# A change to a kernel

A Trainium2 kernel in raw Bass. Each change is traced through the code before it is run; then its result is given, and at the end why.

## The inputs

The reference program's inputs, by name, type and shape:

~~~text
L0_attn_a_x: float32 [1, 2048, 128]
L0_attn_a_Wq: float32 [128, 128]
L0_attn_a_Wk: float32 [128, 128]
L0_attn_a_Wv: float32 [128, 128]
L0_attn_b_Wq: float32 [128, 128]
L0_attn_b_bq: float32 [128]
L0_attn_b_Wk: float32 [128, 128]
L0_attn_b_bk: float32 [128]
L0_attn_b_Wv: float32 [128, 128]
L0_attn_b_bv: float32 [128]
L0_attn_b_Wp: float32 [128, 128]
L0_attn_b_bp: float32 [128]
L0_ffn_Wr: float32 [128, 8]
L0_ffn_br: float32 [8]
L0_ffn_W1: float32 [8, 128, 512]
L0_ffn_b1: float32 [8, 512]
L0_ffn_W2: float32 [8, 512, 128]
L0_ffn_b2: float32 [8, 128]
L1_attn_a_in_proj_w: float32 [512, 128]
L1_attn_a_conv_w: float32 [256, 1, 4]
L1_attn_a_conv_b: float32 [256]
L1_attn_a_x_proj_w: float32 [64, 256]
L1_attn_a_dt_proj_w: float32 [256, 64]
L1_attn_a_dt_proj_b: float32 [256]
L1_attn_a_A_log: float32 [256]
L1_attn_a_D: float32 [256]
L1_attn_a_out_proj_w: float32 [128, 256]
L1_attn_b_W_DQ: float32 [128, 32]
L1_attn_b_b_DQ: float32 [32]
L1_attn_b_W_UQ: float32 [32, 1024]
L1_attn_b_b_UQ: float32 [1024]
L1_attn_b_W_DKV: float32 [128, 32]
L1_attn_b_b_DKV: float32 [32]
L1_attn_b_W_UK: float32 [32, 1024]
L1_attn_b_b_UK: float32 [1024]
L1_attn_b_W_UV: float32 [32, 1024]
L1_attn_b_b_UV: float32 [1024]
L1_attn_b_W_QR: float32 [32, 256]
L1_attn_b_b_QR: float32 [256]
L1_attn_b_W_KR: float32 [128, 32]
L1_attn_b_b_KR: float32 [32]
L1_attn_b_W_O: float32 [1024, 128]
L1_attn_b_b_O: float32 [128]
L1_ffn_kernel: float32 [128, 128]
L1_ffn_bias: float32 [128]
L1_ffn_a: float32 [128, 16]
L1_ffn_b: float32 [16, 128]
L2_attn_a_W_in: float32 [128, 512]
L2_attn_a_conv_w: float32 [256, 1, 3]
L2_attn_a_conv_b: float32 [256]
L2_attn_a_W_B: float32 [256, 16]
L2_attn_a_W_C: float32 [256, 16]
L2_attn_a_A: float32 [16]
L2_attn_a_D: float32 [256]
L2_attn_a_W_out: float32 [256, 128]
L2_attn_b_wq: float32 [16, 128, 8]
L2_attn_b_bq: float32 [16, 1, 8]
L2_attn_b_wk: float32 [16, 128, 8]
L2_attn_b_bk: float32 [16, 1, 8]
L2_attn_b_wv: float32 [16, 128, 8]
L2_attn_b_bv: float32 [16, 1, 8]
L2_attn_b_wo: float32 [128, 128]
L2_attn_b_bo: float32 [128]
L2_ffn_wi: float32 [512, 128]
L2_ffn_bi: float32 [512]
L2_ffn_wo: float32 [128, 512]
L2_ffn_bo: float32 [128]
L2_ffn_lora_A: float32 [8, 16, 128]
L2_ffn_lora_B: float32 [8, 512, 16]
L2_ffn_gate_w: float32 [8, 128]
L2_ffn_gate_b: float32 [8]
L3_attn_a_Wq: float32 [128, 128]
L3_attn_a_Wk: float32 [128, 128]
L3_attn_a_Wv: float32 [128, 128]
L3_attn_a_Wkl: float32 [128, 128]
L3_attn_a_Wvl: float32 [128, 128]
L3_attn_a_haar_Wk: float32 [4, 8, 8]
L3_attn_a_haar_Wv: float32 [4, 8, 8]
L3_attn_a_haar_scale: float32 [4]
L3_attn_a_Wg: float32 [128, 256]
L3_attn_a_bg: float32 [128]
L3_attn_a_Wgo: float32 [1, 128]
L3_attn_a_bgo: float32 [1]
L3_attn_a_Wo: float32 [128, 128]
L3_attn_a_bo: float32 [128]
L3_attn_b_w_qkv: float32 [128, 384]
L3_attn_b_w_out: float32 [128, 128]
L3_attn_b_b_out: float32 [128]
L3_attn_b_mask_logits: float32 [5]
L3_ffn_gate_w: float32 [128, 8]
L3_ffn_gate_b: float32 [8]
L3_ffn_w1: float32 [8, 128, 512]
L3_ffn_b1: float32 [8, 512]
L3_ffn_w2: float32 [8, 512, 128]
L3_ffn_b2: float32 [8, 128]
~~~

## The kernel

This version passes the check below. Parts that the changes do not touch are left out, as marked.

~~~python
from contextlib import ExitStack
import numpy as np
import concourse.bass as bass
from concourse import mybir
F32 = mybir.dt.float32
BF16 = mybir.dt.bfloat16
ACT = mybir.ActivationFunctionType
ALU = mybir.AluOpType
AX = mybir.AxisListType
P = 128
T = 2048
D = 128
NT = T // P
CW = 512
NC = T // CW
# ... lines 16 to 18 left out
def chunk(c):
    return slice(c * CW, (c + 1) * CW)
# ... lines 21 to 23 left out
    def __init__(self, eng, sem, base=0, at=0):
        self.eng, self.sem, self.base, self.n = eng, sem, base, at
    def link(self, ins):
        ins.then_inc(self.sem, 1)
        self.n += 1
        self.eng.wait_ge(self.sem, self.n + self.base)
class Stage:
# ... lines 31 to 37 left out
    def sem(self, name):
        return self.nc.alloc_semaphore(f"{self.name}_{name}")
    def sb(self, name, shape, dt=F32):
        return self.stack.enter_context(self.nc.sbuf_tensor(f"{self.name}_{name}", shape, dt))
    def ps(self, name, shape, dt=F32):
        return self.stack.enter_context(self.nc.psum_tensor(f"{self.name}_{name}", shape, dt))
# ... lines 44 to 47 left out
    def __init__(self, rows, rest, jobs, Vt, Wv, bv=None, turned=None, task=None):
        self.rows, self.rest, self.jobs, self.turned, self.Vt, self.Wv, self.bv, self.task = rows, rest, jobs, turned, Vt, Wv, bv, task
def residual_and_norm(g, pairs=None, bias=None, routed=False, first=False, jobs=(), jobs_ready=None, tables_in=None, heads=None, router=None, tokens=None):
    last = g.last
    nc, X, yT, nT, ident = g.nc, g.X, g.yT, g.nT, g.ident
    HALF = CW // 2
    with Stage(g, "norm") as st:
# ... lines 55 to 61 left out
        XB = 2 if tokens is None else NC
# ... lines 63 to 66 left out
        xn_ready, fwd_ready, nT_ready, dve_done = (st.sem(n) for n in ("xn_ready", "fwd_ready", "nT_ready", "dve_done"))
# ... lines 68 to 214 left out
                def add(n):
                    ps, c, half = pieces[n]
                    at = chunk(c) if half is None else slice(half * HALF, (half + 1) * HALF)
                    if routed:
                        dve.wait_ge(y_added, n + 1)
                        dve.tensor_tensor(X[:, at], X[:, at], g.y2[:, at], ALU.add).then_inc(x_ready, 1)
                        return
                    dve.wait_ge(back_ready, n + 1)
                    if bias is not None:
                        dve.wait_ge(biased, c + 1)
                    dve.tensor_tensor(X[:, at], X[:, at], ps[:, 0:at.stop - at.start], ALU.add).then_inc(x_ready, 1)
# ... lines 226 to 477 left out
        v_ready, ones_ready, dve_done = st.sem("v_ready"), st.sem("ones_ready"), st.sem("dve_done")
# ... lines 479 to 495 left out
E_N = 8
# ... lines 497 to 499 left out
def split3(ch, dve, parts, value, rest):
    ch.link(dve.tensor_copy(parts[0], value))
    ch.link(dve.tensor_tensor(rest, value, parts[0], ALU.subtract))
    ch.link(dve.tensor_copy(parts[1], rest))
    ch.link(dve.tensor_tensor(rest, rest, parts[1], ALU.subtract))
    ch.link(dve.tensor_copy(parts[2], rest))
def pick_two(ch, dve, v, eq, cm, picks):
    for n, (sel, m, order) in enumerate(picks):
# ... lines 508 to 532 left out
        order = W["expert_order"].rearrange("p (t e) -> p t e", e=E_N)
        aps = [st.ps(f"aps{i}", [P, CW]) for i in range(2)]
        a_ready, a_copied = st.sem("a_ready"), st.sem("a_copied")
        dve_done, act_in, act_out = (st.sem(n) for n in ("dve_done", "act_in", "act_out"))
# ... lines 537 to 577 left out
    at = result_rows(n)
# ... lines 579 to 584 left out
def routed_experts(g, probability, name, b2):
    nc, W, v, X = g.nc, g.W, g.logits, g.X
    tokens, results = g.scratch["tokens"], g.scratch["results"]
    S, PICKS = SLOT_TILES, 2 * NT
    QUARTERS, PARTS = 4, 3
    PQ = PICKS // QUARTERS
    WB, XB, YB, AHEAD = 3, 10, 12, 8
# ... lines 592 to 595 left out
    with Stage(g, "routed") as st:
# ... lines 597 to 599 left out
        sums, table, gate_table = hps[0], hps[3], yps[1]
# ... lines 601 to 606 left out
        shares, share_rest = st.sb("shares", [P, 2, NT]), st.sb("share_rest", [P, PICKS])
# ... lines 608 to 614 left out
        slot = st.sb("slot", [P, PICKS])
        slot_i = st.sb("slot_i", [P, 3, PICKS], I32)
        place = st.sb("place", [P, 2, PICKS])
# ... lines 618 to 640 left out
        order = W["expert_order"].rearrange("p (t e) -> p t e", e=E_N)
# ... lines 642 to 899 left out
HIGH = P // 2
# ... lines 901 to 903 left out
ROW = DH + 1
# ... lines 905 to 915 left out
        for j, c, place in tiles:
# ... lines 917 to 983 left out
def load_queries(g, eng, h, a, q_rows, arrived, halves=(0, 1)):
    part = g.scratch["q_parts"][a:a + 1, h * DH:(h + 1) * DH, :]
    n, at = 3 - a, (0, 3, 5)[a] * DH
    for low in (HIGH * x for x in halves):
        eng.dma_start(q_rows[low + at:low + at + n * DH, :], part.to_broadcast([n, DH, T])).then_inc(arrived, 16)
def load_keys(g, eng, h, a, k_rows, arrived, halves=(0, 1)):
    n, at = 3 - a, (0, 3, 5)[a] * DH
    for low in (HIGH * x for x in halves):
# ... lines 992 to 1003 left out
def head_loop(g, Vt, attnT, rows, causal):
    nc = g.nc
    groups, S = exp_steps(causal)
# ... lines 1007 to 1010 left out
    U = len(units)
    SB, PS = 3, 12
    AHEAD = 7 if causal else 8
# ... lines 1014 to 1025 left out
    with Stage(g, "heads") as st:
        sps = [st.ps(f"sps{i}", [P, CW]) for i in range(SB)]
        mps = [st.ps(f"mps{i}", [P, 2 * CW]) for i in range(2)]
        ops = st.ps("ops", [P, CW])
        pslot = [st.sb(f"p{i}", [P, CW]) for i in range(PS)]
        osb = [st.sb(f"osb{i}", [P, CW]) for i in range(2)]
# ... lines 1032 to 1037 left out
        mx = [st.sb(f"mx{i}", [P, NT, 2]) for i in range(2)]
        m, mrest = st.sb("m", [P, NT]), st.sb("mrest", [P, NT])
        mparts = st.sb("mparts", [P, 3, NT], BF16)
        mT = [st.sb(f"mT{i}", [3 * NT, P], BF16) for i in range(2)]
        m_in = [st.sem(f"m_in{i}") for i in range(SETS)]
        o_out = [st.sem(f"o_out{i}") for i in range(2)]
# ... lines 1044 to 1062 left out
        with nc.Block() as block:
# ... lines 1064 to 1123 left out
            def _(pe):
                def max_pass(xs):
                    for x in xs:
# ... lines 1127 to 1132 left out
                        for b in range(0, w, CW):
                            n = min(CW, w - b)
                            low = HIGH if b and h else 0
# ... lines 1136 to 1151 left out
                def scores(h, n, j, c, off, _place):
# ... lines 1153 to 1161 left out
                    for low in range(0, P if diag else 0, QUAD):
                        ins = pe.matmul(sps[e % SB][low:low + QUAD, 0:P], g.ident_bf[:, low:low + QUAD], g.mask_k[:], start=False, stop=True,
                                        tile_position=(0, low))
                    ins.then_inc(sc_ready, 1)
                def product(h, s):
# ... lines 1167 to 1174 left out
                    for n, j, c, off, place in groups[s]:
# ... lines 1176 to 1181 left out
                        else:
                            ins = pe.matmul(ops[row:row + ROW, off:CW], Vt[:, j, h, :], p, start=(s == 0), stop=(causal or s == NG - 1),
                                            tile_position=(0, row), skip_group_check=causal)
# ... lines 1185 to 1217 left out
            def _(act):
# ... lines 1219 to 1237 left out
                for h in range(HEADS):
                    for group in groups:
                        for n, _j, _c, off, _place in group:
                            e, x = entry(h, n), h * S + n
                            act.wait_ge(sc_ready, e + 1)
                            if x >= PS:
                                old_h, old_n = divmod(x - PS, S)
# ... lines 1245 to 1290 left out
def plain_attention(g):
    W, ready = g.W, g.loaded["L2b"]
    with ExitStack() as mem:
        Vt = mem.enter_context(g.nc.sbuf_tensor("L2b_v", [P, NT, HEADS, ROW], F32))
# ... lines 1295 to 1301 left out
        head_loop(g, Vt, attnT, rows, causal=False)
        residual_and_norm(g, [(attnT, W["L2b_wo"])], W["L2b_bo"], router=(W["L2f_gw"], W["L2f_gb"], g.loaded["L2f"]))
def rotary_attention(g):
    nc, W, ready = g.nc, g.W, g.loaded["L0b"]
    with ExitStack() as mem:
        Vt = mem.enter_context(nc.sbuf_tensor("L0b_v", [P, NT, HEADS, ROW], F32))
# ... lines 1308 to 1326 left out
        head_loop(g, Vt, attnT, rows, causal=True)
        residual_and_norm(g, [(attnT, W["L0b_Wp"])], W["L0b_bp"], router=(W["L0f_Wr"], W["L0f_br"], g.loaded["L0f"]), tokens=g.scratch["tokens"])
N_FREQ = DH // 2 + 1
def filtered_attention(g):
    nc, W, ready = g.nc, g.W, g.loaded["L3b"]
    with ExitStack() as mem:
        Vt = mem.enter_context(nc.sbuf_tensor("L3b_v", [P, NT, HEADS, ROW], F32))
        rows = HeadRows(mem.enter_context(Stage(g, "head_rows")), SETS, TWICE, g.minus[0:3, :], True)
        with ExitStack() as inner:
            qT = inner.enter_context(nc.sbuf_tensor("L3b_qT", [P, T], F32))
            kT = inner.enter_context(nc.sbuf_tensor("L3b_kT", [P, T], F32))
            with Stage(g, "filter") as st:
                basis, filt, mask = st.sb("basis", [P, N_FREQ, P]), st.sb("filt", [P, P]), st.sb("mask", [P, N_FREQ])
                filtered = [st.sb(f"filtered_{n}", [P, P]) for n in "qk"]
                basis_in, mask_ready, done, multiplied, kept = (st.sem(n) for n in ("basis_in", "mask_ready", "done", "multiplied", "kept"))
# ... lines 1342 to 1373 left out
        head_loop(g, Vt, attnT, rows, causal=False)
# ... lines 1375 to 1593 left out
def quantized_linear(g):
    nc, W, ready = g.nc, g.W, g.loaded["L1f"]
    if not g.l1f_made:
        g.l1f_made = True
        with Stage(g, "quantize") as st:
# ... lines 1599 to 1601 left out
            rows_ready, turned, top_ready, spread, done = (st.sem(n) for n in ("rows_ready", "turned", "top_ready", "spread", "done"))
            with nc.Block() as block:
# ... lines 1604 to 1612 left out
                def _(dve):
                    ch = Chain(dve, done)
                    dve.wait_ge(ready, 16)
                    dve.tensor_reduce(rowmax[:], W["L1f_kernel"], AX.X, ALU.max, apply_absolute_value=True).then_inc(rows_ready, 1)
                    dve.wait_ge(turned, 1)
                    dve.tensor_reduce(top[:], ps[:], AX.X, ALU.max).then_inc(top_ready, 1)
# ... lines 1619 to 1729 left out
def lora_experts(g):
    nc, nT, yT, W, ready = g.nc, g.nT, g.yT, g.W, g.loaded["L2f"]
    BANKS, UNITS = 4, NC * NF
    with ExitStack() as stages:
# ... lines 1734 to 1737 left out
        st = stages.enter_context(Stage(g, "lora"))
        eps, vps = st.ps("eps", [P, CW]), st.ps("vps", [P, CW])
        ops = [st.ps(f"ops{i}", [P, CW]) for i in range(2)]
# ... lines 1741 to 1748 left out
        with nc.Block() as block:
            @block.tensor
            def _(pe):
# ... lines 1752 to 1761 left out
                def base(u):
# ... lines 1763 to 1807 left out
            def _(act):
# ... lines 1809 to 1811 left out
                def relu(u, which, there, done):
# ... lines 1813 to 1816 left out
                    act.activation(hr[which][u % 2][:], hps[u % BANKS][:], ACT.Relu, bias=W["L2f_bi"][:, f:f + 1]).then_inc(done, 1)
# ... lines 1818 to 1851 left out
MLA_H, DC, DK = 8, 32, 128
MLA_SCALE = 1.0 / float(np.sqrt(DK + DC))
KC = 2 * DC
TRIPLE = 3 * DC
def latent_attention(g):
    nc, W, ready, nT = g.nc, g.W, g.loaded["L1b"], g.nT
    with Stage(g, "mla_mem") as mem:
        keys = mem.sb("keys", [P, T])
        Vt = mem.sb("Vt", [P, NT, 64])
# ... lines 1861 to 1865 left out
        with Stage(g, "mla_loop_mem") as lm:
            kh = [lm.sb(f"kh{i}", [P, T]) for i in range(3)]
# ... lines 1868 to 1874 left out
            with Stage(g, "mla_prep") as st:
# ... lines 1876 to 1886 left out
                with nc.Block() as block:
                    @block.tensor
                    def _(pe):
# ... lines 1890 to 1897 left out
                        for h in range(MLA_H):
                            q = 32 * (h % 4)
                            pe.matmul(bps[h // 4][q:q + 32, :], uv[:, h, :], wo[:, h, :], start=True, stop=True,
                                      tile_position=(0, q))
# ... lines 1902 to 1905 left out
                    def _(pool):
# ... lines 1907 to 1910 left out
                        for c in range(NC):
                            r = slice(DC * c, DC * (c + 1))
                            pool.tensor_copy(queries[r, :], cq[r, chunk(c)]).then_inc(copied, 1)
                    @block.vector
                    def _(dve):
# ... lines 1916 to 1919 left out
                        dve.memset(Vt[:, :, DC:2 * DC], 1.0)
                        dve.memset(rough_q[TRIPLE:TRIPLE + 3, :], 1.0)
                        dve.wait_ge(g_ready, 1)
                        for low in (0, KC):
                            for out, value in copies(slice(low, low + DC), gps[low:low + DC, :, :]):
                                dve.tensor_copy(out, value)
                        for c in range(2):
                            at = slice(2 * CW * c, 2 * CW * (c + 1))
                            dve.wait_ge(rounded, c + 1)
                            dve.tensor_tensor(rough_q[KC:TRIPLE, at], cq[KC:TRIPLE, at], rough_q[KC:TRIPLE, at], ALU.subtract)
                        dve.wait_ge(v_ready, 1)
                        dve.tensor_tensor(Vt[:, :, 0:DC], vps[:], W["L1b_bkv"].unsqueeze(1).to_broadcast([P, NT, DC]), ALU.add)
# ... lines 1932 to 1938 left out
                    def _(act):
                        for low in (DC, KC + DC):
                            for out, value in copies(slice(low, low + DC), rope[low:low + DC]):
                                act.activation(out, value, ACT.Identity)
                        for c in range(2):
                            at = slice(2 * CW * c, 2 * CW * (c + 1))
                            act.activation(rough_q[0:TRIPLE, at], cq[0:TRIPLE, at], ACT.Identity).then_inc(rounded, 1)
# ... lines 1946 to 1950 left out
                        act.activation(g.decay[:], g.decay[:], ACT.Exp, scale=-1.0).then_inc(on_act, 1)
            latent_head_loop(g, kh, queries, rough_q, q_side, minus, keys, maps, tilt, Vt, pc)
        residual_and_norm(g, [(pc[0], Bm[:, 0, :]), (pc[1], Bm[:, 1, :])], ybias[:])
def latent_head_loop(g, kh, queries, rough_q, q_side, minus, keys, maps, tilt, Vt, pc):
    nc = g.nc
    S = NT * 2
# ... lines 1957 to 1969 stand in the diff
    with Stage(g, "latent_heads") as st:
        ring = [st.ps(f"ring{i}", [P, 2 * CW]) for i in range(RING)]
        ops = st.ps("ops", [P, CW])
        misc = st.ps("misc", [P, CW])
        tps = misc[:, 0:P // 2].bitcast(BF16)
        tilt_rows = misc[:].bitcast(BF16)
        rough_k = [st.sb(f"rough_k{i}", [P, T], BF16) for i in range(2)]
# ... lines 1977 to 2019 stand in the diff
        passes = [("keys", 0, 0), ("keys", 0, 1)] + [("max", 0, u) for u in range(4)] + [("keys", 1, 0), ("keys", 1, 1)]
        passes += [("max", 0, u) for u in range(4, U)] + [("max", 1, u) for u in range(AHEAD)]
        for h in range(MLA_H):
            for p in range(S):
                passes.append(("score", h, p))
                if p % 2:
                    passes += [("max", *unit) for q in (p - 1, p) for unit in maxima_at(h, q)]
                if h + 2 < MLA_H and p in MAKE:
                    passes.append(("keys", h + 2, MAKE.index(p)))
        place = {which: n for n, which in enumerate(passes)}
        def pair_of(which):
            return ring[place[which] % RING]
        def bank(which, x):
# ... lines 2033 to 2052 stand in the diff
                def store(sp, h):
# ... lines 2054 to 2060 stand in the diff
                load_tilt(0)
                load_tilt(1)
                for h in range(MLA_H):
                    sp.wait_ge(m_copied, h + 1)
                    for c in range(NC):
                        for a in range(3):
                            at = a * NT + TPC * c
                            sp.dma_start(q_side[h % 2][DC * c + a:DC * c + a + 1, :], mT[h % 2][at:at + TPC, :]).then_inc(m_in[h % 2], 16)
                    if h + 2 < MLA_H:
                        sp.wait_ge(sc_ready, 2 * S * h + 1)
                        load_tilt(h + 2)
                    if h:
                        store(sp, h - 1)
                store(sp, MLA_H - 1)
# ... lines 2075 to 2087 stand in the diff
                    wait_for_banks(pe, ("keys", h, pair))
                    for x in range(2):
                        half = slice(KC * x, KC * (x + 1))
                        pe.matmul(bank(("keys", h, pair), x), maps[half, h, :], keys[half, chunk(2 * pair + x)], start=True, stop=True).then_inc(k_ready, 1)
                def max_pair(h, u):
                    i, pair = u % NT, u // NT
                    if i == 0:
                        pe.wait_ge(k_rest, 2 * h + pair + 1)
                    if u == 0:
                        pe.wait_ge(tilt_in[h % 2], 16 * (h // 2 + 1))
                    wait_for_banks(pe, ("max", h, u))
                    for x in range(2):
                        ins = pe.matmul(bank(("max", h, u), x), rough_q[0:K_ROWS, tile(i)], rough_k[h % 2][0:K_ROWS, chunk(2 * pair + x)],
                                        start=True, stop=True)
                    ins.then_inc(mx_ready, 1)
# ... lines 2103 to 2109 stand in the diff
                        pe.wait_ge(m_in[h % 2], 16 * 3 * NC * (h // 2 + 1))
                        pe.wait_ge(k_copied, 2 * h + 2)
                    wait_for_banks(pe, ("score", h, p))
                    for x in range(2):
                        c = 2 * (p % 2) + x
                        r = slice(DC * c, DC * (c + 1))
                        pe.matmul(bank(("score", h, p), x), kh[h % 3][r, tile(p // 2)], queries[r, :], start=True, stop=False,
                                  tile_position=(DC * c, 0))
                    for x in range(2):
                        c = 2 * (p % 2) + x
                        r = slice(DC * c, DC * (c + 1))
                        pe.matmul(bank(("score", h, p), x), minus[r, :], q_side[h % 2][r, :], start=False, stop=True,
                                  tile_position=(DC * c, 0)).then_inc(sc_ready, 1)
                def product(h, j):
# ... lines 2124 to 2150 stand in the diff
                for t in range(NT):
                    ins = pe.matmul(ops[:, 8 * t:8 * (t + 1)], keys[0:KC, tile(t)], tilt[0:KC, :], start=True, stop=True)
                ins.then_inc(tilt_ready, 1)
                pe.wait_ge(tilt_split, 1)
                for h in range(MLA_H):
                    ins = pe.transpose(tilt_rows[0:PARTS, h * P:(h + 1) * P], tilt_parts[:, h].rearrange("p a t -> p (a t)"), g.ident_bf[:])
                ins.then_inc(tilt_turned, 1)
                for u in range(4):
                    max_pair(0, u)
                for pair in range(2):
                    make_keys(1, pair)
                for u in range(4, U):
                    max_pair(0, u)
                for u in range(AHEAD // 2):
                    max_pair(1, u)
                pe.wait_ge(tilt_copied, 1)
                turn_max(0)
                for u in range(AHEAD // 2, AHEAD):
                    max_pair(1, u)
                pe.wait_ge(tilt_scaled, 1)
                for h in range(MLA_H):
                    for p in range(S):
                        scores(h, p)
                        if p % 2:
                            for unit in maxima_at(h, p - 1):
                                max_pair(*unit)
                            if p > 1:
                                product(h, p // 2 - 1)
                            elif h:
                                product(h - 1, NT - 1)
                            for unit in maxima_at(h, p):
# ... lines 2182 to 2188 stand in the diff
                product(LASTH, NT - 1)
                denominators(LASTH)
            @block.scalar
            def _(act):
# ... lines 2193 to 2201 stand in the diff
                        act.wait_ge(m_in[h % 2], 16 * 3 * NC * (h // 2))
                    act.activation(mT[h % 2][:], tps, ACT.Identity).then_inc(m_copied, 1)
                def take_product(h):
# ... lines 2205 to 2211 stand in the diff
                act.activation(tiltT[:], tilt_rows[0:PARTS, :].rearrange("p (h q) -> p h q", q=P), ACT.Identity).then_inc(tilt_copied, 1)
                act.activation(tilt_bias[:], ops[:, 0:MLA_H * NT].rearrange("p (t h) -> p h t", h=MLA_H), ACT.Identity, scale=MLA_SCALE).then_inc(tilt_scaled, 1)
                for pair in range(2):
                    take_keys(1, pair)
                copy_max(0)
                act.wait_ge(tilt_scaled, 1)
                for h in range(MLA_H):
                    for p in range(S):
                        n = S * h + p
                        act.wait_ge(sc_ready, 2 * n + 2)
                        if n >= SLOTS:
                            old_h, old_p = (n - SLOTS) // S, (n - SLOTS) % S
                            act.wait_ge(pv_done, NT * old_h + old_p // 2 + 1)
                            taken(act, old_p, old_h)
                        act.activation(slot(p, h)[:], pair_of(("score", h, p))[:], ACT.Exp, scale=MLA_SCALE,
                                       bias=tilt_bias[:, h, p // 2:p // 2 + 1]).then_inc(ex_done, 1)
                        if h and p == 1:
# ... lines 2229 to 2244 stand in the diff
                LINKS = 6
                def split_tilt():
                    dve.wait_ge(tilt_ready, 1)
                    value = ops[:, 0:MLA_H * NT].rearrange("p (t h) -> p h t", h=MLA_H)
                    ch = Chain(dve, tilt_split_done)
                    split3(ch, dve, [tilt_parts[:, :, a, :] for a in range(3)], value, tilt_rest)
                    dve.nop().then_inc(tilt_split, 1)
# ... lines 2252 to 2281 stand in the diff
                    rest_of_keys(0, pair)
                dve.wait_ge(dve_cleared, 1)
                for u in range(8):
                    maximum(0, u)
                for pair in range(2):
# ... lines 2287 to 2292 stand in the diff
                for h in range(MLA_H):
                    for p in range(S):
                        if p % 2:
                            for q in (p - 1, p):
                                for unit in maxima_at(h, q):
# ... lines 2298 to 2319 stand in the diff
STRIP = 64
NEAR = STRIP + WINDOW
LEVELS = 4
def load_nine(g, sp, h, q_rows, k_rows, arrived):
    q = by_head(g.scratch["q_parts"])[h].unsqueeze(1).to_broadcast([3 * DH, 3, T])
    sp.dma_start(q_rows[0:PAIRS * DH, :], q).then_inc(arrived, 16)
# ... lines 2326 to 2330 left out
DIRECT = 2
DIRECT_IN = 16 * 6
LOCAL_FILLED = 4
def local_head_loop(g, Vt, attnT, rows_of):
    nc = g.nc
    G = NC
    N = HEADS * G
    LEAD, LAG = 8, 2
    def rows_there(h):
        first = DIRECT_IN if h % LOCAL_SETS < DIRECT else NINE_IN + (16 if h % LOCAL_SETS == LOCAL_FILLED else 0)
# ... lines 2341 to 2346 left out
    TURN_AT.update({G * h - 5: h for h in range(3, HEADS)})
    with Stage(g, "local_heads") as st:
        qs, ks = [*rows_of.qs, st.sb("q_more", [P, T], BF16)], [*rows_of.ks, st.sb("k_more", [P, T], BF16)]
        rows_in = [*rows_of.rows_in, st.sem("more_in")]
# ... lines 2351 to 2354 left out
        ops = [st.ps(f"ops{i}", [P, CW]) for i in range(2)]
        pslot = [st.sb(f"p{i}", [P, CW]) for i in range(4)]
        osb = [st.sb(f"osb{i}", [P, CW]) for i in range(2)]
# ... lines 2358 to 2360 left out
        mrest = st.sb("mrest", [P, NT])
        mparts = st.sb("mparts", [P, 3, NT], BF16)
        mT = [st.sb(f"mT{i}", [3 * NT, P], BF16) for i in range(2)]
        m_in = [st.sem(f"m_in{i}") for i in range(LOCAL_SETS)]
        o_out, o_more = [st.sem(f"o_out{i}") for i in range(2)], [st.sem(f"o_more{i}") for i in range(2)]
        (dve_cleared, sc_ready, ex_done, pv_done, mx_ready, mx_taken, m_split, m_turned, m_copied, o_copied, spread_in,
         inverted, spread_done, joined, v_shifted) = (st.sem(n) for n in (
             "dve_cleared", "sc_ready", "ex_done", "pv_done", "mx_ready", "mx_taken", "m_split", "m_turned",
# ... lines 2369 to 2372 left out
        def store_rows(eng, h, tiles, done):
            rows = attnT[h * DH:(h + 1) * DH, :].rearrange("r (x c t) -> r c x t", x=G, c=TPC)
            for c in tiles:
                at = 32 * c
                eng.dma_start(rows[:, c], osb[h % 2][at:at + DH, :].rearrange("r (x t) -> r x t", x=G)).then_inc(done, 16)
        with nc.Block() as block:
            @block.gpsimd
            def _(pool):
# ... lines 2381 to 2383 left out
                def split(h):
                    pool.wait_ge(mx_taken, G * (h + 1))
                    if h:
                        pool.wait_ge(m_turned, h)
# ... lines 2388 to 2390 left out
                for h in range(HEADS):
                    if h + 3 < HEADS:
                        split(h + 3)
                    pool.wait_ge(o_copied, h + 1)
                    store_rows(pool, h, (0, 1, 2), o_more[h % 2])
                    pool.dma_start(z[h * NC:(h + 1) * NC, :], osb[h % 2][DH:P:32, :]).then_inc(o_more[h % 2], 16)
            @block.sync
            def _(sp):
                def load(sp, h):
                    load_nine(g, sp, h, qs[h % LOCAL_SETS], ks[h % LOCAL_SETS], rows_in[h % LOCAL_SETS])
                def put_maxima(sp, h):
                    sp.wait_ge(m_copied, h + 1)
                    sp.dma_start(qs[h % LOCAL_SETS][PAIRS * DH:PAIRS * DH + 3, :], mT[h % 2][:]).then_inc(m_in[h % LOCAL_SETS], 16)
                def store(sp, h):
                    sp.wait_ge(o_copied, h + 1)
                    store_rows(sp, h, (3,), o_out[h % 2])
                sp.wait_ge(rows_of.filled, rows_of.FILLED)
                sp.wait_ge(rows_of.stored, rows_of.STORED)
                load(sp, 2)
                rows_of.fill(sp, ks[LOCAL_FILLED], rows_in[LOCAL_FILLED])
                sp.dma_start(Vs[0:P // 2, 1:NT], Vt[P // 2:P, 0:NT - 1]).then_inc(v_shifted, 16)
                sp.dma_start(Vs[P // 2:P, 1:NT], Vt[0:P // 2, 1:NT]).then_inc(v_shifted, 16)
                load(sp, 3)
                sp.dma_start(spread[:], g.big["local_spread"].rearrange("p (c q) -> p c q", q=P)).then_inc(spread_in, 16)
                sp.wait_ge(rows_of.stored_high, rows_of.STORED)
# ... lines 2416 to 2427 left out
                for i in range(2):
                    sp.wait_ge(o_out[i], STORED * HEADS // 2)
                    sp.wait_ge(o_more[i], MORE * HEADS // 2)
            @block.tensor
            def _(pe):
                def max_group(n):
# ... lines 2434 to 2437 left out
                    if n >= 2:
                        pe.wait_ge(mx_taken, n - 1)
                    seen = masks["query_first" if x == 0 else "query"]
                    for low in range(0, P, STRIP):
                        pe.matmul(bank[low:low + STRIP, 0:TPC * NEAR], g.ident_bf[:, low:low + STRIP], seen[:], start=True, stop=False,
                                  tile_position=(0, low))
# ... lines 2444 to 2449 left out
                    ins.then_inc(mx_ready, 1)
                def turn_max(h):
                    pe.wait_ge(m_split, 5 * (h + 1))
                    if h:
                        pe.wait_ge(m_copied, h)
                    pe.transpose(turned[:], mparts[:].rearrange("p a t -> p (a t)"), g.ident_bf[:]).then_inc(m_turned, 1)
                def scores(n):
# ... lines 2457 to 2460 left out
                    if n >= 3:
                        pe.wait_ge(ex_done, n - 2)
# ... lines 2463 to 2472 left out
                def product(n):
                    h, x = divmod(n, G)
                    pe.wait_ge(ex_done, n + 1)
                    if n == 0:
                        pe.wait_ge(v_shifted, 32)
                        pe.wait_ge(dve_cleared, 2)
                    if x == 0 and h >= 2:
                        pe.wait_ge(o_copied, h - 1)
# ... lines 2481 to 2488 left out
                done = G + 2
# ... lines 2490 to 2508 left out
            def _(act):
                def copy_max(h):
                    act.wait_ge(m_turned, h + 1)
                    if h >= 2:
                        act.wait_ge(m_in[(h - 2) % LOCAL_SETS], m_there(h - 2))
                    act.activation(mT[h % 2][:], turned[:], ACT.Identity).then_inc(m_copied, 1)
                def copy_out(h):
                    act.wait_ge(pv_done, G * (h + 1))
                    if h >= 2:
                        act.wait_ge(o_out[h % 2], STORED * (h // 2))
                        act.wait_ge(o_more[h % 2], MORE * (h // 2))
                    act.activation(osb[h % 2][:], ops[h % 2][:], ACT.Identity).then_inc(o_copied, 1)
                copy_max(0)
                act.wait_ge(m_copied, 1)
                act.dma_start(qs[0][PAIRS * DH:PAIRS * DH + 3, :], mT[0][:]).then_inc(m_in[0], 16)
                for n in range(N):
# ... lines 2525 to 2528 left out
                    act.activation(pslot[n % 4][:], sps[n % 3][:], ACT.Exp, scale=SCALE).then_inc(ex_done, 1)
# ... lines 2530 to 2535 left out
            def _(dve):
                for n in range(N):
                    h, x = divmod(n, G)
                    if n == G:
                        for o in ops:
                            dve.memset(o[:], 0.0).then_inc(dve_cleared, 1)
                    if x == 0 and h >= 2:
                        dve.wait_ge(m_split, 5 * (h - 1))
                    dve.wait_ge(mx_ready, n + 1)
                    dve.tensor_reduce(m[h % 2][:, TPC * x:TPC * (x + 1)], mps[n % 2][:, 0:TPC * NEAR].rearrange("p (c k) -> p c k", c=TPC),
                                      AX.X, ALU.max).then_inc(mx_taken, 1)
                for i in range(2):
                    dve.wait_ge(o_out[i], STORED * HEADS // 2)
                    dve.wait_ge(o_more[i], MORE * HEADS // 2)
                dve.reciprocal(z[:], z[:]).then_inc(inverted, 1)
# ... lines 2551 to 2559 left out
def phi(dve, out, e, r, exp_ready, rounded, done, n):
# ... lines 2561 to 2563 left out
    dve.scalar_tensor_tensor(out, e, 1.0, r, ALU.add, ALU.add).then_inc(done, 1)
# ... lines 2565 to 2567 left out
VH = DH * HEADS
# ... lines 2569 to 2635 left out
def linear_levels(g, qp, qtok, ntok, Wc, tri, means, own_head, fixed_in, glob):
    nc, nT = g.nc, g.nT
    with Stage(g, "linear") as st:
# ... lines 2639 to 2653 left out
        sums = [st.sb(f"sums{i}", [P, TPC, VH + HEADS]) for i in range(3)]
# ... lines 2655 to 2662 left out
        LEAD = 6
# ... lines 2664 to 2667 left out
        with nc.Block() as block:
# ... lines 2669 to 2775 left out
            def _(dve):
# ... lines 2777 to 2793 left out
                def sum_terms(n):
                    G = n // TPC
# ... lines 2796 to 2807 left out
                def invert(G):
                    dve.wait_ge(den_done, G + 1)
                    dve.reciprocal(rec[G % 3][:], rec[G % 3][:]).then_inc(rec_ready, 1)
# ... lines 2811 to 2824 left out
            def _(pool):
                def keys(p):
# ... lines 2827 to 2900 left out
def hale_attention(g):
    nc, nT, W, ready = g.nc, g.nT, g.W, g.loaded["L3a"]
    with Stage(g, "hale_mem") as mem:
        local = mem.sb("local", [P, T])
        with Stage(g, "hale_masks") as masks:
            Vt = masks.sb("Vt", [P, NT, HEADS, ROW])
# ... lines 2907 to 2927 left out
        with Stage(g, "hale_global") as st:
# ... lines 2929 to 2945 left out
            with Stage(g, "mix") as mx:
                done = mx.sem("done")
# ... lines 2948 to 3093 left out
def hale_fixed():
    s, t = np.arange(P)[:, None], np.arange(P)[None, :]
    parts = [(s <= t) * 1.0]
# ... lines 3097 to 3100 left out
    return np.concatenate(parts, axis=1).astype(np.float32)
# ... lines 3102 to 3108 left out
def filter_basis():
    lag = np.arange(P)[:, None] - np.arange(P)[None, :]
    same = (np.arange(P)[:, None] // DH) == (np.arange(P)[None, :] // DH)
    parts = [np.where(same, (1 if f in (0, DH // 2) else 2) / DH * np.cos(2 * np.pi * f * lag / DH), 0.0) for f in range(N_FREQ)]
    return np.concatenate(parts, axis=1).astype(np.float32)
# ... lines 3114 to 3127 left out
def shape_constants():
# ... lines 3129 to 3146 left out
    pair = np.zeros((3 * P, 32))
# ... lines 3148 to 3157 left out
def build(nc, x_dram, group_dram, shapes, consts_dram, const_cols, once, big, out_dram, scratch):
    g = Globals()
    g.nc, g.out_dram, g.big, g.scratch, g.stage_count = nc, out_dram, big, scratch, 0
    with ExitStack() as ctx:
        def sb(name, shape, dt=F32):
            return ctx.enter_context(nc.sbuf_tensor(name, shape, dt))
        g.X, g.nT, g.yT = sb("X", [P, T]), sb("nT", [P, T]), sb("yT", [P, T])
# ... lines 3165 to 3178 left out
        at = 0
# ... lines 3180 to 3216 left out
                    dve.tensor_copy(t[0:32, :], g.W["pair"][:, i * P:(i + 1) * P])
# ... lines 3218 to 3263 left out
        at = 0
# ... lines 3265 to 3271 left out
    at, const_cols = 0, []
# ... lines 3273 to 3284 left out
~~~

## The check

Each version is built for the chip and then run in the instruction-level simulator with its race detector on. The run must end, and the outputs must be finite and agree with the reference within bounds. A version can fail by a data race, a semaphore race, a deadlock, NaN or inf, wrong values, a read of memory that it has not written, or a refusal by the build. The simulator fills memory that was never written with NaN and refuses most reads of bytes that still belong to an earlier tile.

## Change 1, to the kernel above

~~~diff
--- before.py
+++ after.py
@@ -1957,13 +1957,14 @@
     U = NT * 2
     RING = 3
     SLOTS = 6
-    AHEAD = 6
+    AHEAD = 10
     SUMS = 9
-    MAKE = (17, 21)
-    TURNED = 29
+    MAKE = (13, 17)
+    TURNED = 25
     LAG = 3
     INVERT = (11, 12, 13, 14)
-    BY_DVE = tuple(range(26, S))
+    DIRECT = 12
+    ADDS = DIRECT - 1
     PARTS = 3 * NT
     LASTH = MLA_H - 1
     K_ROWS = TRIPLE + 3
@@ -1977,43 +1978,35 @@
         tiltT = st.sb("tiltT", [PARTS, MLA_H, P], BF16)
         tilt_bias = st.sb("tilt_bias", [P, MLA_H, NT])
         psum = [st.sb(f"psum{i}", [P, 2, 2 * CW]) for i in range(2)]
-        dsum = st.sb("dsum", [P, 2, 2 * CW])
         pslot = [st.sb(f"p{i}", [P, 2 * CW]) for i in range(SLOTS)]
         tilt_rest = pslot[0][:, 0:P].rearrange("p (h t) -> p h t", h=MLA_H)
         tilt_parts = pslot[1][:].bitcast(BF16)[:, 0:MLA_H * PARTS].rearrange("p (h a t) -> p h a t", h=MLA_H, a=3)
-        osb = [st.sb(f"osb{i}", [P, CW]) for i in range(2)]
-        mx, m, mrest = st.sb("mx", [P, NT, 2]), st.sb("m", [P, NT]), st.sb("mrest", [P, NT])
+        osb = st.sb("osb", [P, CW])
+        mx = st.sb("mx", [P, NT, 2])
+        m, mrest = misc[:, P:P + NT], misc[:, P + NT:P + 2 * NT]
         mparts = st.sb("mparts", [P, P // NT, NT], BF16)
         mT = [st.sb(f"mT{i}", [P, P], BF16) for i in range(2)]
         m_in = [st.sem(f"m_in{i}") for i in range(2)]
         tilt_in = [st.sem(f"tilt_in{i}") for i in range(2)]
         (k_ready, k_copied, k_rounded, k_rest, sc_ready, ex_done, pv_done, z_done, mx_ready, mx_taken, m_split,
-         m_turned, m_copied, o_copied, z_copied, o_out, dve_done, dve_cleared) = (st.sem(n) for n in (
+         m_turned, m_copied, o_copied, o_out, dve_done, dve_cleared) = (st.sem(n) for n in (
              "k_ready", "k_copied", "k_rounded", "k_rest", "sc_ready", "ex_done", "pv_done", "z_done",
-             "mx_ready", "mx_taken", "m_split", "m_turned", "m_copied", "o_copied", "z_copied", "o_out", "dve_done", "dve_cleared"))
+             "mx_ready", "mx_taken", "m_split", "m_turned", "m_copied", "o_copied", "o_out", "dve_done", "dve_cleared"))
         tilt_ready, tilt_split_done, tilt_split, tilt_turned, tilt_scaled, tilt_copied = (st.sem(n) for n in (
             "tilt_ready", "tilt_split_done", "tilt_split", "tilt_turned", "tilt_scaled", "tilt_copied"))
         o_inverted, o_divided, o_late = st.sem("o_inverted"), st.sem("o_divided"), st.sem("o_late")
-        pool_added = [st.sem(f"pool_added{i}") for i in range(2)]
-        dve_added = [st.sem(f"dve_added{i}") for i in range(2)]
+        added = [st.sem(f"added{i}") for i in range(2)]
+        added_last = [st.sem(f"added_last{i}") for i in range(2)]
         def rows_of(h):
             return pc[h // 4][DC * (h % 4):DC * (h % 4 + 1), :]
-        def with_dve(h, p):
-            return p in BY_DVE if h < LASTH else p % 2 == 1 or p >= 24
-        by_pool = [[[p for p in range(x, S, 2) if not with_dve(h, p)] for x in range(2)] for h in range(MLA_H)]
-        by_dve = [[[p for p in range(x, S, 2) if with_dve(h, p)] for x in range(2)] for h in range(MLA_H)]
-        def sums_before(shares, x, h):
-            return sum(max(0, len(shares[i][x]) - 1) for i in range(h))
-        def sums_of(shares, x, h):
-            return sums_before(shares, x, h + 1)
-        def sums_at(h):
-            return SUMS if h < LASTH else 5
         def slot(p, h):
             return pslot[(S * h + p) % SLOTS]
+        def sums_done(h):
+            return (added_last, 0) if h == LASTH else (added, ADDS * h)
         def taken(eng, p, h):
-            x = p % 2
-            shares, done = (by_dve, dve_added) if with_dve(h, p) else (by_pool, pool_added)
-            eng.wait_ge(done[x], sums_before(shares, x, h) + max(1, shares[h][x].index(p)))
+            if p // 2 < DIRECT:
+                done, base = sums_done(h)
+                eng.wait_ge(done[p % 2], base + max(1, p // 2))
         def maxima_at(h, p):
             v = h * U + p + AHEAD
             return [(1 + v // U, v % U)] if v < U * LASTH else []
@@ -2033,20 +2026,20 @@
             return pair_of(which)[:, x * CW:(x + 1) * CW]
         freed = {place["score", h, p]: (ex_done, S * h + p + 1) for h in range(MLA_H) for p in range(S)}
         freed.update({place["max", h, u]: (mx_taken, U * h + u + 1) for h in range(MLA_H) for u in range(U)})
-        freed.update({place["keys", h, x]: (k_copied, 2 * h + x + 1) for h in range(MLA_H) for x in range(2)})
+        freed.update({place["keys", h, x]: (k_rest, 2 * h + x + 1) for h in range(MLA_H) for x in range(2)})
         assert sorted(freed) == list(range(len(passes)))
         def wait_for_banks(pe, which):
             if place[which] >= RING:
                 pe.wait_ge(*freed[place[which] - RING])
         def half_of(pair):
             return slice(2 * CW * pair, 2 * CW * (pair + 1))
-        def add(eng, sums, shares, done, n, x, h):
-            order, before = shares[h][x], sums_before(shares, x, h)
-            eng.wait_ge(ex_done, S * h + order[n] + 1)
-            if n > 1:
-                eng.wait_ge(done[x], before + n - 1)
-            so_far = slot(order[0], h)[:] if n == 1 else sums[:, x, :]
-            eng.tensor_tensor(sums[:, x, :], so_far, slot(order[n], h)[:], ALU.add).then_inc(done[x], 1)
+        def add_pair(eng, h, j, x):
+            done, base = sums_done(h)
+            eng.wait_ge(ex_done, S * h + 2 * j + x + 1)
+            if j > 1:
+                eng.wait_ge(done[x], base + j - 1)
+            so_far = slot(x, h)[:] if j == 1 else psum[h % 2][:, x, :]
+            eng.tensor_tensor(psum[h % 2][:, x, :], so_far, slot(2 * j + x, h)[:], ALU.add).then_inc(done[x], 1)
         with nc.Block() as block:
             @block.sync
             def _(sp):
@@ -2054,7 +2047,7 @@
                     sp.wait_ge(o_divided, h + 1)
                     for c in range(NC if h + 1 < MLA_H else 2):
                         q = DC * c
-                        sp.dma_start(rows_of(h)[:, chunk(c)], osb[0][q:q + DC, :]).then_inc(o_out, 16)
+                        sp.dma_start(rows_of(h)[:, chunk(c)], osb[q:q + DC, :]).then_inc(o_out, 16)
                 def load_tilt(h):
                     sp.dma_start(rough_k[h % 2][TRIPLE:K_ROWS, :], tiltT[:, h, :]).then_inc(tilt_in[h % 2], 16)
                 sp.wait_ge(tilt_copied, 1)
@@ -2075,13 +2068,12 @@
                 sp.wait_ge(o_out, 16 * NC * (MLA_H - 1) + 32)
             @block.gpsimd
             def _(pool):
-                for h in range(MLA_H):
+                for h in range(LASTH):
                     if h >= 2:
                         pool.wait_ge(z_done, h - 1)
-                    for n in range(1, NT):
+                    for j in range(1, DIRECT):
                         for x in range(2):
-                            if n < len(by_pool[h][x]):
-                                add(pool, psum[h % 2], by_pool, pool_added, n, x, h)
+                            add_pair(pool, h, j, x)
             @block.tensor
             def _(pe):
                 def make_keys(h, pair):
@@ -2103,7 +2095,7 @@
                 def turn_max(h):
                     pe.wait_ge(m_split, h + 1)
                     if h >= 2:
-                        pe.wait_ge(z_copied, h - 1)
+                        pe.wait_ge(o_divided, h - 1)
                     pe.transpose(tps, mparts[:].rearrange("p a t -> p (a t)"), g.ident_bf[:]).then_inc(m_turned, 1)
                 def scores(h, p):
                     if p == 0:
@@ -2124,27 +2116,28 @@
                     pe.wait_ge(ex_done, S * h + 2 * j + 2)
                     if j == 0 and h:
                         pe.wait_ge(o_copied, h)
+                    if j == DIRECT:
+                        if h:
+                            pe.wait_ge(o_divided, h)
+                        if h + 1 < MLA_H:
+                            pe.wait_ge(m_copied, h + 2)
+                    at = [slot(2 * j + c // 2, h)[:, (c % 2) * CW:(c % 2 + 1) * CW] for c in range(NC)]
+                    if j >= DIRECT:
+                        for c in range(NC):
+                            pe.matmul(misc[DC * c:DC * (c + 1), :], Vt[:, 0, DC:2 * DC], at[c], start=(j == DIRECT), stop=False,
+                                      tile_position=(0, DC * c))
                     for c in range(NC):
-                        at = (c % 2) * CW
-                        ins = pe.matmul(ops[DC * c:DC * (c + 1), :], Vt[:, j, 0:DC],
-                                        slot(2 * j + c // 2, h)[:, at:at + CW], start=(j == 0), stop=(j == NT - 1),
+                        ins = pe.matmul(ops[DC * c:DC * (c + 1), :], Vt[:, j, 0:DC], at[c], start=(j == 0), stop=(j == NT - 1),
                                         tile_position=(0, DC * c))
                     ins.then_inc(pv_done, 1)
                 def denominators(h):
+                    done, base = sums_done(h)
                     for x in range(2):
-                        pe.wait_ge(pool_added[x], sums_of(by_pool, x, h))
-                        pe.wait_ge(dve_added[x], sums_of(by_dve, x, h))
-                    if h:
-                        pe.wait_ge(z_copied, h)
-                    if h + 1 < MLA_H:
-                        pe.wait_ge(m_copied, h + 2)
-                    sums = [(psum[h % 2], by_pool), (dsum, by_dve)]
+                        pe.wait_ge(done[x], base + ADDS)
                     for c in range(NC):
-                        parts = [t for t, shares in sums if len(shares[h][c // 2]) > 1]
-                        for t in parts:
-                            ins = pe.matmul(misc[DC * c:DC * (c + 1), :], Vt[:, 0, DC:2 * DC],
-                                            t[:, c // 2, (c % 2) * CW:(c % 2 + 1) * CW],
-                                            start=t is parts[0], stop=t is parts[-1], tile_position=(0, DC * c))
+                        ins = pe.matmul(misc[DC * c:DC * (c + 1), :], Vt[:, 0, DC:2 * DC],
+                                        psum[h % 2][:, c // 2, (c % 2) * CW:(c % 2 + 1) * CW],
+                                        start=False, stop=True, tile_position=(0, DC * c))
                     ins.then_inc(z_done, 1)
                 for pair in range(2):
                     make_keys(0, pair)
@@ -2182,7 +2175,7 @@
                                 max_pair(*unit)
                         if h + 2 < MLA_H and p in MAKE:
                             make_keys(h + 2, MAKE.index(p))
-                        if h and p == sums_at(h):
+                        if h and p == SUMS:
                             denominators(h - 1)
                         if h + 1 < MLA_H and p == TURNED:
                             turn_max(h + 1)
@@ -2193,9 +2186,8 @@
                 def take_keys(h, pair):
                     at, n = half_of(pair), 2 * h + pair + 1
                     act.wait_ge(k_ready, 2 * n)
+                    act.activation(rough_k[h % 2][0:TRIPLE, at], pair_of(("keys", h, pair))[0:TRIPLE, :], ACT.Identity).then_inc(k_rounded, 1)
                     act.activation(kh[h % 3][:, at], pair_of(("keys", h, pair))[:], ACT.Identity).then_inc(k_copied, 1)
-                    act.wait_ge(k_copied, n)
-                    act.activation(rough_k[h % 2][0:TRIPLE, at], kh[h % 3][0:TRIPLE, at], ACT.Identity).then_inc(k_rounded, 1)
                 def copy_max(h):
                     act.wait_ge(m_turned, h + 1)
                     if h >= 2:
@@ -2205,7 +2197,7 @@
                     act.wait_ge(pv_done, NT * (h + 1))
                     if h:
                         act.wait_ge(o_out, 16 * NC * h)
-                    act.activation(osb[0][:], ops[:], ACT.Identity).then_inc(o_copied, 1)
+                    act.activation(osb[:], ops[:], ACT.Identity).then_inc(o_copied, 1)
                 for pair in range(2):
                     take_keys(0, pair)
                 act.wait_ge(tilt_turned, 1)
@@ -2229,16 +2221,12 @@
                             take_product(h - 1)
                         if h + 2 < MLA_H and p in MAKE:
                             take_keys(h + 2, MAKE.index(p))
-                        if h and p == sums_at(h):
-                            act.wait_ge(z_done, h)
-                            act.wait_ge(o_divided, h - 1)
-                            act.activation(osb[1][:], misc[:], ACT.Identity).then_inc(z_copied, 1)
                         if h + 1 < MLA_H and p == TURNED:
                             copy_max(h + 1)
                 take_product(LASTH)
                 act.wait_ge(o_divided, MLA_H)
                 for c in range(2, NC):
-                    act.dma_start(rows_of(LASTH)[:, chunk(c)], osb[0][DC * c:DC * (c + 1), :]).then_inc(o_late, 16)
+                    act.dma_start(rows_of(LASTH)[:, chunk(c)], osb[DC * c:DC * (c + 1), :]).then_inc(o_late, 16)
                 act.wait_ge(o_late, 32)
             @block.vector
             def _(dve):
@@ -2252,30 +2240,25 @@
                 def rest_of_keys(h, pair):
                     dve.wait_ge(k_rounded, 2 * h + pair + 1)
                     low = rough_k[h % 2][DC:KC, half_of(pair)]
-                    dve.tensor_tensor(low, kh[h % 3][DC:KC, half_of(pair)], low, ALU.subtract).then_inc(k_rest, 1)
+                    dve.wait_ge(k_copied, 2 * h + pair + 1)
+                    dve.tensor_tensor(low, pair_of(("keys", h, pair))[DC:KC, :], low, ALU.subtract).then_inc(k_rest, 1)
                 def maximum(h, u):
                     dve.wait_ge(mx_ready, U * h + u + 1)
                     dve.tensor_reduce(mx[:, u % NT, u // NT:u // NT + 1], pair_of(("max", h, u))[:], AX.X, ALU.max).then_inc(mx_taken, 1)
                 def split_max(h):
                     dve.wait_ge(mx_taken, U * (h + 1))
                     ch = Chain(dve, dve_done, base=LINKS * h)
-                    ch.link(dve.tensor_reduce(m[:], mx[:], AX.X, ALU.max))
-                    split3(ch, dve, [mparts[:, a, :] for a in range(3)], m[:], mrest[:])
+                    ch.link(dve.tensor_reduce(m, mx[:], AX.X, ALU.max))
+                    split3(ch, dve, [mparts[:, a, :] for a in range(3)], m, mrest)
                     assert ch.n == LINKS
                     dve.nop().then_inc(m_split, 1)
-                def sum_late(h, p):
-                    n = by_dve[h][p % 2].index(p)
-                    if p == min(by_dve[h][0] + by_dve[h][1]) and h:
-                        dve.wait_ge(z_done, h)
-                    if n:
-                        add(dve, dsum, by_dve, dve_added, n, p % 2, h)
-                def invert(h, piece, z):
-                    at = slice(piece * CW // 4, (piece + 1) * CW // 4)
-                    dve.reciprocal(osb[1][:, at], z[:, at]).then_inc(o_inverted, 1)
+                def invert(h, piece):
+                    at = misc[:, piece * CW // 4:(piece + 1) * CW // 4]
+                    dve.reciprocal(at, at).then_inc(o_inverted, 1)
                 def divide(h):
                     dve.wait_ge(o_inverted, 4 * (h + 1))
                     dve.wait_ge(o_copied, h + 1)
-                    dve.tensor_tensor(osb[0][:], osb[0][:], osb[1][:], ALU.mult).then_inc(o_divided, 1)
+                    dve.tensor_tensor(osb[:], misc[:], osb[:], ALU.mult).then_inc(o_divided, 1)
                 dve.memset(mparts[:], 0.0).then_inc(dve_cleared, 1)
                 split_tilt()
                 for pair in range(2):
@@ -2287,6 +2270,7 @@
                     rest_of_keys(1, pair)
                 for u in range(8, U):
                     maximum(0, u)
+                dve.wait_ge(tilt_copied, 1)
                 split_max(0)
                 for u in range(AHEAD):
                     maximum(1, u)
@@ -2298,22 +2282,19 @@
                                     maximum(*unit)
                                     if unit[1] == U - 1:
                                         split_max(unit[0])
-                        old_h, old_p = (S * h + p - LAG) // S, (S * h + p - LAG) % S
-                        if old_h >= 0 and with_dve(old_h, old_p):
-                            sum_late(old_h, old_p)
+                        if h == LASTH and LAG <= p < 2 * DIRECT + LAG and (p - LAG) // 2:
+                            add_pair(dve, h, (p - LAG) // 2, (p - LAG) % 2)
                         if h + 2 < MLA_H and p - LAG in MAKE:
                             rest_of_keys(h + 2, MAKE.index(p - LAG))
                         if h and p in INVERT:
                             if p == INVERT[0]:
-                                dve.wait_ge(z_copied, h)
-                            invert(h - 1, INVERT.index(p), osb[1])
+                                dve.wait_ge(z_done, h)
+                            invert(h - 1, INVERT.index(p))
                         if h and p == INVERT[-1] + 2:
                             divide(h - 1)
-                for p in range(S - LAG, S):
-                    sum_late(LASTH, p)
                 dve.wait_ge(z_done, MLA_H)
                 for piece in range(4):
-                    invert(LASTH, piece, misc)
+                    invert(LASTH, piece)
                 divide(LASTH)
 WINDOW = 64
 BLOCK_Q = 64
~~~

### Trace

1. Hunks in order.
 - Constants: AHEAD 6→10, MAKE (17,21)→(13,17), TURNED 29→25; DIRECT=12 and ADDS=11 are new; BY_DVE goes. LAG=3 and RING=3 stay.
 - Memory: dsum goes; osb becomes one tile; m and mrest move to `misc` columns 128:144 and 144:160. z_copied, pool_added and dve_added go; added and added_last come.
 - freed: keys passes are released by k_rest instead of k_copied.
 - add becomes add_pair on psum[h % 2].
 - Pool: heads 0 to 6, j 1 to 11.
 - PE: turn_max waits o_divided; products with j≥12 also accumulate into misc; denominators closes that group.
 - ACT: take_keys rounds straight from PSUM, then copies; the copy of misc goes.
 - DVE: rest_of_keys reads the ring; split_max works in misc; split_max(0) waits tilt_copied; invert and divide work on misc; last-head adds are on DVE.

2. Names and operands. The semaphore tuple has 17 targets and 17 strings, so it unpacks. m and mrest are fp32 in PSUM written by VectorE, a 4-byte write, which the Trainium skill's PSUM page allows. `tensor_tensor(rest, value, parts[0])` has one PSUM input, and so has `tensor_tensor(osb[:], misc[:], osb[:], ALU.mult)`. rest_of_keys reads ring partitions 32:64 and rough_k partitions 32:64: one PSUM input, one SBUF. Pool touches only psum and pslot, both SBUF. Legal.

3. Does the ring bank in take_keys meet two engines at once? ACT reads it twice, and DVE waits `k_copied, 2 * h + pair + 1` before reading, which follows both ACT reads. Release on k_rest then protects the DVE read from the next matmul. So the change of freed is needed; what remains is whether k_rest comes early enough, because DVE now stands in the release path.

4. Places in the prologue. `passes` starts: keys(0,0)=0, keys(0,1)=1, max(0,0..3)=2..5, keys(1,0)=6, keys(1,1)=7, max(0,4)=8, max(0,5)=9, max(0,6)=10. wait_for_banks uses `freed[place[which] - RING]` with RING=3.
 - max(0,1), place 3: k_rest≥1. DVE has done rest_of_keys(0, pair) first. Fine.
 - max(0,2), place 4: k_rest≥2. Fine.
 - max(0,3), place 5: mx_taken≥1. Fine.
 - keys(1,0), place 6: mx_taken≥2. Fine.
 - keys(1,1), place 7: mx_taken≥3. Fine.
 - max(0,4), place 8: place 5 is max(0,3), so mx_taken≥4. Fine.
 - max(0,5), place 9: place 6 is keys(1,0), so `(k_rest, 2*1+0+1)` = k_rest≥3.

5. Who raises k_rest to 3? Only rest_of_keys, by its `.then_inc(k_rest, 1)`: the third increment is rest_of_keys(1,0). DVE's order is rest_of_keys(0, pair), `dve.wait_ge(dve_cleared, 1)`, `for u in range(8): maximum(0, u)`, then `for pair in range(2): rest_of_keys(1, pair)`. So maximum(0,0) to maximum(0,7) precede it. maximum(0,5) begins with `dve.wait_ge(mx_ready, U * h + u + 1)`, that is mx_ready≥6. The sixth increment of mx_ready comes from max_pair(0,5).

6. Is there another way round? PE emits `for u in range(4): max_pair(0, u)`, make_keys(1, 0), make_keys(1, 1), `for u in range(4, U): max_pair(0, u)`, in one program stream, so max_pair(0,5) is the sixth incrementer and stands at k_rest≥3. DVE passes maximum(0,4), with mx_ready=5, then stands at mx_ready≥6. k_rest is 2. ACT can finish take_keys(1, 0) and take_keys(1, 1), since make_keys(1,1) was issued; that lifts k_rounded and k_copied to 4 but not k_rest. With the old k_copied release, ACT would have freed place 6 without DVE, and range(8) was harmless. Now PE waits for DVE and DVE for PE: a cycle.

7. The same pattern in the main loop, as a cross-check. Head 0, p=13 appends score 13, max for 12 and 13, keys(2,0) at place k; score 14 is k+1, score 15 is k+2, and the max unit of q=14, v=0+14+10=24, that is (1,24), is k+3. It waits k_rest≥5. DVE runs maximum(1,24) at p=15 but rest_of_keys(2,0) at p=16, since `p - LAG in MAKE` gives 16. A second cycle stands there, for every head with h+2<8.

8. misc sharing, briefly. split_max(h+1) runs on DVE at p=21 (v%32=31), after divide(h-1) at p=16. turn_max(h+1) at p=25 waits m_split h+2 and, for h≥1, o_divided h. product(h,12) at p=27 waits m_copied h+2 and o_divided h. denominators(h) at p=9 of the next head precedes `dve.wait_ge(z_done, h)` at p=11. No transpose falls between the start at j=12 and the stop in denominators, so the bank's written bits survive. The tilt rows, which fill misc, are read by ACT before tilt_copied, and split_max(0) waits for that. Ordered.

9. Sums, briefly. Pool does 11 adds per parity per head, base 11·h, matching `sums_done`. Slot reuse for pairs j<12 waits max(1, j) through taken; for j≥12 pv_done covers both products, issued before its increment. On the last head, DVE's range p 5 to 26 gives j=1 to 11 for both parities, against added_last 11. The count agrees. psum reuse waits z_done h-1 for h≥2 on Pool; DVE's head 7 uses psum[1], last read by denominators(5), and DVE waited z_done 6 at head 6. Closed.

10. Weighing. Everything that runs before the stall (the tilt split, first keys, five maxima) is ordered by printed waits, so no race or bad read is seen earlier. The stall rests on places 6 and 9, which are counted from printed lines, and it occurs on every schedule. The forecast is that PE stops at max_pair(0,5) waiting for k_rest≥3 while DVE stops at maximum(0,5) waiting for mx_ready≥6, and the run never ends.

Verdict before the run: it deadlocks (chance of passing: 3 in 100).

### Result

The version deadlocked.

~~~text
DeadlockException: Deadlock detected!
simulate(): machine quiescent with 46 timeline(s) still parked — deadlock:
  core 0 I-19313: parked on SemWait { wait: SyncWait { sync_type: semaphore, id: 164, ant_name: Some("21_latent_heads_m_copied"), wait_mode: sem_ge_imm, wait_value: Some(1), wait_reg: None }, receive_overhead_ns: 0 }
  core 0 I-19470: parked on SemWait { wait: SyncWait { sync_type: semaphore, id: 157, ant_name: Some("21_latent_heads_ex_done"), wait_mode: sem_ge_imm, wait_value: Some(3), wait_reg: None }, receive_overhead_ns: 35 }
  core 0 I-19976: parked on SemWait { wait: SyncWait { sync_type: semaphore, id: 155, ant_name: Some("21_latent_heads_k_rest"), wait_mode: sem_ge_imm, wait_value: Some(3), wait_reg: None }, receive_overhead_ns: 29 }
[cut]
~~~

## Trying a fix

Steps 4 to 6 found this fault: I-19976, parked on k_rest≥3, is max_pair(0,5). I-19313 (m_copied≥1, sync) and I-19470 (ex_done≥3, gpsimd) only follow; the rest is cut. Both rest_of_keys placements, step 7's too, must precede the maxima that need their banks.

~~~diff
--- before.py
+++ after.py
@@ -2265,9 +2265,9 @@
                     rest_of_keys(0, pair)
                 dve.wait_ge(dve_cleared, 1)
-                for u in range(8):
+                for u in range(4):
                     maximum(0, u)
                 for pair in range(2):
                     rest_of_keys(1, pair)
-                for u in range(8, U):
+                for u in range(4, U):
                     maximum(0, u)
                 dve.wait_ge(tilt_copied, 1)
@@ -2285,6 +2285,6 @@
                         if h == LASTH and LAG <= p < 2 * DIRECT + LAG and (p - LAG) // 2:
                             add_pair(dve, h, (p - LAG) // 2, (p - LAG) % 2)
-                        if h + 2 < MLA_H and p - LAG in MAKE:
-                            rest_of_keys(h + 2, MAKE.index(p - LAG))
+                        if h + 2 < MLA_H and p - 1 in MAKE:
+                            rest_of_keys(h + 2, MAKE.index(p - 1))
                         if h and p in INVERT:
                             if p == INVERT[0]:
~~~

After maximum(0,3) the vector engine raises k_rest to 3 and 4, which needs only keys already issued. In the loop it does so at p=14 and 18, before the maxima of p=15 and 19, and the scalar engine's take_keys at p=13 and 17 does not wait for it. Counts stay unchanged. The risk is a second fault in the new sharing of misc or in the sums, which the deadlock hid; their printed waits appear to close. Chance of passing: 85 in 100.

The patched version passed the check.

The run confirms that the two edits together end the deadlock and that the later misc sharing and sums pass in the simulator; the patched version was not run on a chip. The patch cures the fault. The prologue edit and the `p - 1 in MAKE` edit were not tested apart. It gives up slack: in the head loop rest_of_keys now follows take_keys by one step of p instead of three. The printed code also shows another place to mend, which was not run: let rest_of_keys read `kh[h % 3]` again after its wait on k_copied, and release the key banks by k_copied, which follows both ACT reads.

## Why change 1 failed

The rule is the code's own semaphore arithmetic: a release counts only if its engine can reach it without first needing something that the waiting engine issues after its wait. In the passing kernel ACT alone freed the key banks through k_copied, so `range(8)` and `p - LAG in MAKE` did no harm. The engines of a chip wait on the same semaphores, so it would hang too (not run).

The trace in hindsight. Steps 4 to 6 decided it, and the parked wait agrees with them. Step 7's second cycle is real by the code: max(1,24) waits for k_rest≥5, while rest_of_keys(2,0) stands at p=16, after maximum(1,24) at p=15. The failing run never reached it, and the patched version moves it to p=14. The patched version leaves the misc sharing and the sums of steps 8 and 9 as they are, so its pass supports those closings for the simulator.

To carry over. When a ring slot's release moves to a semaphore raised by another engine, list the places that wait on it and check that this engine reaches the releasing instruction before any instruction that needs those later places. Do so in the prologue and in the steady loop.
